# A change to a kernel

A Trainium2 kernel in raw Bass. Each change is traced through the code before it is run; then its result is given, and at the end why.

## The inputs

From the reference program:

~~~python
kernel_name = 'mk_xattn_ffn_d1_seqx_r2_7ed6f2'
~~~

The reference program's inputs, by name, type and shape:

~~~text
x: float32 [16, 224, 512]
ctx_1024: float32 [16, 750, 512]
L0_xattn_Wq: float32 [512, 512]
L0_xattn_Wk: float32 [512, 512]
L0_xattn_Wv: float32 [512, 512]
L0_xattn_Wo: float32 [512, 512]
L0_ffn_W_sw: float32 [512, 8]
L0_ffn_b_sw: float32 [8]
L0_ffn_W1: float32 [8, 512, 2048]
L0_ffn_b1: float32 [8, 2048]
L0_ffn_W2: float32 [8, 2048, 512]
L0_ffn_b2: float32 [8, 512]
~~~

## The kernel

This version passes the check below. Parts that the changes do not touch are left out, as marked.

~~~python
from contextlib import ExitStack
import concourse.bass as bass
from concourse import mybir
ALU = mybir.AluOpType
ACT = mybir.ActivationFunctionType
AX_X = mybir.AxisListType.X
F32 = mybir.dt.float32
F32R = mybir.dt.float32r
BF16 = mybir.dt.bfloat16
I32 = mybir.dt.int32
U32 = mybir.dt.uint32
P = 128
EPS = 1e-5
STRETCH = 2.0 ** 0.5 / 1.41421
NOWHERE = 65536.0
C_ID, C_LOW, C_ONE, C_BASE, C_RANK, C_TOK, C_END = 0, 128, 240, 352, 368, 384, 386
def wait_alone(eng, sem, count, settled):
    if not isinstance(count, int):
        count = eng.compute_val(count)
        eng.wait_ge(settled, 1)
    eng.wait_ge(sem, count)
def later(eng, sem, count):
    if not (isinstance(count, int) and count <= 0):
        eng.wait_ge(sem, count)
MID_LINKS = 36
class Links:
    def __init__(self, eng, sem):
        self.eng, self.sem, self.base, self.n = eng, sem, 0, 0
    def __call__(self, instruction):
        instruction.then_inc(self.sem, 1)
        self.n += 1
    def count(self):
        return self.base + self.n
    def done(self):
        self.eng.wait_ge(self.sem, self.count())
class Shapes:
    def __init__(self, x, ctx_t, w1, w2):
        self.B, self.L, self.D = x.shape
# ... lines 39 to 47 left out
        self.KC = self.D // P
# ... lines 49 to 52 left out
        self.ROW = 2 * self.D + 4
def attention_phase(nc, sh, x, ctx_t, wk_t, wv_t, wq_t, wo_t, w_sw, b_sw, consts, slots, loads, out):
    B, L, D, S, KC, G, NS, TP, NT = sh.B, sh.L, sh.D, sh.S, sh.KC, sh.G, sh.NS, sh.TP, sh.NT
    SP, HALF, HD, ROW, E, CAP, T = sh.SP, sh.HALF, sh.HD, sh.ROW, sh.E, sh.CAP, sh.T
    NI = G * NS
    SCALE = float(HD) ** -0.5
    KQ = 12 * 16
    CLEARS = 8
    with ExitStack() as ctx:
        def sb(name, shape, dt=F32):
            return ctx.enter_context(nc.sbuf_tensor(name, shape, dt))
        def sem(name):
            return ctx.enter_context(nc.semaphore(name))
        ps_s = ctx.enter_context(nc.psum_tensor("ps_scores", [P, 2, 2, 512], F32))
        ps_o = ctx.enter_context(nc.psum_tensor("ps_o", [P, 512], F32))
        ps_a = ctx.enter_context(nc.psum_tensor("ps_a", [P, 512], F32))
        ps_b = ctx.enter_context(nc.psum_tensor("ps_b", [P, 512], F32))
        ps_c = ctx.enter_context(nc.psum_tensor("ps_c", [P, 512], F32))
        w_hl = {n: sb(f"w{n}_hl", [P, 2, KC, D], F32R) for n in "kvqo"}
# ... lines 72 to 90 left out
        x_res = x_res_all[0:TP]
        rows_all = sb("rows", [P, NT, ROW])
        rows = rows_all[0:TP]
        xn2 = sb("xn2", [TP, NT, D])
        st1 = sb("st1", [TP, NT, 6])
# ... lines 96 to 106 left out
        hot = sb("hot", [TP, NT, E])
        hot16 = sb("hot16", [TP, NT, E], BF16)
        sgp = sb("sgp", [TP, NT, E])
        sgn = sb("sgn", [TP, NT, E])
        prb = sb("prb", [TP, NT, E])
        posb = sb("posb", [TP, NT, E])
        eoff = sb("eoff", [TP, NT, E])
        cum = sb("cum", [TP, E])
        red = sb("red", [TP, 12, NT])
        slot_i = sb("slot_i", [TP, NT], I32)
        drop_i = sb("drop_i", [TP, NT], I32)
        cst_in, router_in = sem("cst_in"), sem("router_in")
        wk_in = [sem(f"wk_in{k}") for k in range(KC)]
        w_in = [None] + [sem(f"w_in{i}") for i in (1, 2, 3)]
        raw_in = [sem(f"raw_in{k}") for k in range(4)]
        x_in_s = sem("x_in_s")
        xres_in = sem("xres_in")
        kst_in = [sem("kst_in0"), sem("kst_in1")]
        qst_in = sem("qst_in")
        sent = sem("sent")
        k_proj, v_proj, q_proj = sem("k_proj"), sem("v_proj"), sem("q_proj")
        xn_turned, wo_out, x2_turned = sem("xn_turned"), sem("wo_out"), sem("x2_turned")
        logits_out, pos_out = sem("logits_out"), sem("pos_out")
        scores_out, pv_out = sem("scores_out"), sem("pv_out")
        w_hi, w_lo = sem("w_hi"), sem("w_lo")
        ctx_hi, ctx_lo, first_hi = sem("ctx_hi"), sem("ctx_lo"), sem("first_hi")
        k_hi, k_lo, q_hi, q_lo = sem("k_hi"), sem("k_lo"), sem("q_hi"), sem("q_lo")
# ... lines 134 to 136 left out
        router_sig = sem("router_sig")
        prep, mhalf_set = sem("prep"), sem("mhalf_set")
        loads_ready = sem("loads_ready")
        counts_read = sem("counts_read")
        cleared = sem("cleared")
        var1_ready, var2_ready = sem("var1_ready"), sem("var2_ready")
        rstd1_ready, rstd2_ready = sem("rstd1_ready"), sem("rstd2_ready")
# ... lines 144 to 147 left out
        three = ((0, 0), (0, 1), (1, 0))
        w_order = (("k", wk_t), ("v", wv_t), ("q", wq_t), ("o", wo_t))
        def as_weights(t, dims):
            return t.rearrange(f"p {dims} -> p ({dims})")[:, 0:KC * D].rearrange("p (c d) -> p c d", d=D)
        w_tmp = (v_sb[:, 0:4, :], as_weights(probs[:], "a b c"), as_weights(rows_all[:], "a b"),
                 as_weights(probs[:], "a b c"))
        K_BUF, Q_BUF = (0, 0, 1, 0), 1
        def ctx_raw(k):
            return raw[:, k, :] if k < 2 else (x_in_all, x_res_all)[k - 2][:].rearrange("p i d -> p (i d)")[:, 0:S]
        def k_bank(g, h):
            return ((ps_a, ps_b), (ps_b, ps_c), (ps_b, ps_a), (ps_c, ps_a))[g][h]
        def o_out(g):
            return ps_o if g < G - 1 else ps_c
        def v_bank(t):
            return (ps_b, ps_c, ps_a, ps_a, ps_b, ps_c)[t]
        turn_bank, q_bank = (ps_b, ps_c), (ps_a, ps_b)
        x2_bank = (ps_a, ps_c)
        o_bank = (ps_c, ps_a)
        def hold(eng, s, count):
            wait_alone(eng, s, count, mhalf_set)
        def after(eng, s, count):
            if not (isinstance(count, int) and count <= 0):
                hold(eng, s, count)
        def x_rows(b):
            return x[b].rearrange("(i p) d -> p i d", p=TP)
        block = ctx.enter_context(nc.Block())
        @block.sync
        def _(sp):
            for k in range(KC):
                sp.dma_start(ctx_raw(k), ctx_t[0, k]).then_inc(raw_in[k], 16)
                sp.dma_start(w_tmp[0][:, k, :], wk_t[:, k, :]).then_inc(wk_in[k], 16)
            sp.dma_start(w_tmp[1], wv_t).then_inc(w_in[1], 16)
            sp.dma_start(cst[:], consts).then_inc(cst_in, 16)
            sp.dma_start(w_tmp[2], wq_t).then_inc(w_in[2], 16)
            hold(sp, ctx_lo, 3)
            sp.dma_start(x_in, x_rows(0)).then_inc(x_in_s, 16)
            hold(sp, w_lo, KC + 1)
            sp.dma_start(w_tmp[3], wo_t).then_inc(w_in[3], 16)
            sp.dma_start(sw_raw[:], w_sw).then_inc(router_in, 16)
            sp.dma_start(bsw[:], b_sw.partition_broadcast(TP)[:, None, :].broadcast_to([TP, NT, E])).then_inc(router_in, 16)
            def stack_k(b, g, heads=range(4)):
                if 0 in heads:
                    hold(sp, k_lo, 8 * b + 2 * g + 2)
                    after(sp, scores_out, NI * b + NS * (g - 1))
                for j in heads:
                    for s, part in enumerate((0, 0, 1)):
                        sp.dma_start(k_st[32 * s:32 * s + 32, g % 2, j, :].bitcast(F32),
                                     kq_hl[32 * j:32 * j + 32, K_BUF[g], part, 0:S].bitcast(F32)).then_inc(kst_in[g % 2], 16)
            def stack_q(b):
                hold(sp, q_lo, 2 * b + 2)
                after(sp, scores_out, NI * b)
                for j in range(4):
                    for s, part in enumerate((0, 1, 0)):
                        sp.dma_start(q_st[32 * s:32 * s + 32, j, :, :].rearrange("p g l -> p (g l)").bitcast(F32),
                                     kq_hl[32 * j:32 * j + 32, Q_BUF, part, :].bitcast(F32)).then_inc(qst_in, 16)
            def body(b, last=False, first=False):
                if first:
                    stack_k(b, 0)
                    stack_q(b)
                else:
                    stack_q(b)
                    stack_k(b, 0)
                if not last:
                    hold(sp, ctx_lo, 4 * b + 3)
                    hold(sp, xn_turned, 2 * b + 2)
                    sp.dma_start(x_in, x_rows(b + 1)).then_inc(x_in_s, 16)
                    for k in (0, 1):
                        hold(sp, ctx_lo, 4 * b + k + 1)
                        sp.dma_start(ctx_raw(k), ctx_t[b + 1, k]).then_inc(raw_in[k], 16)
                if not first:
                    hold(sp, x2_ready, 2 * b)
                if not last:
                    hold(sp, ctx_lo, 4 * b + 4)
                    sp.dma_start(ctx_raw(3), ctx_t[b + 1, 3]).then_inc(raw_in[3], 16)
                stack_k(b, 1)
                stack_k(b, 2)
                stack_k(b, 3, (0, 1))
                if not last:
                    hold(sp, xn_turned, 2 * b + 4)
                    sp.dma_start(ctx_raw(2), ctx_t[b + 1, 2]).then_inc(raw_in[2], 16)
                stack_k(b, 3, (2, 3))
                if not last:
                    hold(sp, ctx_lo, 4 * b + 8)
                sp.dma_start(x_res, x_rows(b)).then_inc(xres_in, 16)
# ... lines 232 to 236 left out
        def _(pool):
            link = Links(pool, pool_link)
            nc.gpsimd.memset(mhalf[:], -0.5).then_inc(mhalf_set, 1)
            def split_hi(b):
                first = isinstance(b, int) and b == 0
                for k in range(2 if first else 0, KC):
                    hold(pool, raw_in[k], 16 * (b + 1))
                    if k == 0:
                        after(pool, k_proj, 8 * b)
                    nc.gpsimd.tensor_copy(ctx_hl[:, 0, k, :], ctx_raw(k)).then_inc(ctx_hi, 2 if first else 1)
            def inverse_std(ready, done, mv, var, rstd, n):
                hold(pool, ready, n + 1)
                link(nc.gpsimd.tensor_scalar(var[:], mv[:, :, 1], EPS, None, ALU.add))
                hold(pool, pool_link, link.count())
                nc.gpsimd.tensor_tensor(rstd[:], var[:], mhalf[:], ALU.pow).then_inc(done, 1)
            def scatter(r):
                hold(pool, rows_ready, r + 1)
                hold(pool, sent, 64 * r + 16 * CLEARS)
                for i in range(NT):
                    nc.gpsimd.indirect_dma_start(
                        out=slots, out_offset=bass.IndirectOffsetOnAxis(ap=slot_i[:, i:i + 1].bitcast(U32), axis=0),
                        in_=rows[:, i, :], in_offset=None, bounds_check=T - 1, oob_is_err=False).then_inc(sent, 16)
                for i in range(NT):
                    nc.gpsimd.indirect_dma_start(
                        out=out, out_offset=bass.IndirectOffsetOnAxis(ap=drop_i[:, i:i + 1].bitcast(U32), axis=0),
                        in_=xn2[:, i, :], in_offset=None, bounds_check=T - 1, oob_is_err=False).then_inc(sent, 16)
            def clear(parts):
                hold(pool, cleared, 2)
                n = T // TP // CLEARS
                for q in parts:
                    dst = slots[q * n * TP:(q + 1) * n * TP, :].rearrange("(i p) c -> p i c", p=TP)
                    pool.dma_start(dst, rows[:, 0:1, :].broadcast_to([TP, n, ROW])).then_inc(sent, 16)
            split_hi(0)
            hold(pool, mhalf_set, 1)
            inverse_std(var1_ready, rstd1_ready, mv1, var1, rstd1, 0)
            def body(b, first=False, last=False):
                if not first:
                    inverse_std(var2_ready, rstd2_ready, mv2, var2, rstd2, b - 1)
                if first:
                    hold(pool, kst_in[0], KQ)
                    clear(range(3))
                if not last:
                    inverse_std(var1_ready, rstd1_ready, mv1, var1, rstd1, b + 1)
                if first:
                    hold(pool, kst_in[1], KQ)
                    clear(range(3, 4))
                if not last:
                    split_hi(b + 1)
                if first:
                    clear(range(4, CLEARS))
                if not first:
                    scatter(b - 1)
            body(0, first=True)
            assert link.n == 2
            with pool.Fori(1, B - 1) as b:
                link.base, link.n = 2 * b, 0
                body(b)
            link.base, link.n = 2 * (B - 1), 0
            body(B - 1, last=True)
            inverse_std(var2_ready, rstd2_ready, mv2, var2, rstd2, B - 1)
            scatter(B - 1)
            hold(pool, sent, 64 * B + 16 * CLEARS)
        @block.scalar
        def _(act):
            for k in range(KC):
                act.wait_ge(wk_in[k], 16)
                nc.scalar.copy(w_hl["k"][:, 0, k], w_tmp[0][:, k, :]).then_inc(w_hi, 1)
            def weights(n):
                act.wait_ge(w_in[n], 16)
                nc.scalar.copy(w_hl[w_order[n][0]][:, 0], w_tmp[n]).then_inc(w_hi, 1)
            weights(1)
            def k_split(b, g, h):
                if h == 0:
                    if g == 0:
                        later(act, kst_in[1], KQ * 2 * b)
                    elif g == 1:
                        act.wait_ge(kst_in[0], KQ * (2 * b + 1))
                    elif g == 2:
                        act.wait_ge(qst_in, KQ * (b + 1))
                    else:
                        act.wait_ge(kst_in[1], KQ * (2 * b + 1))
                act.wait_ge(k_proj, 8 * b + 2 * g + h + 1)
                bank = k_bank(g, h)
                nc.scalar.copy(kq_hl[:, K_BUF[g], 0, h * HALF:(h + 1) * HALF], bank[:, h:h + HALF]).then_inc(k_hi, 1)
            def turned(b, i, source, done, sem_in):
                act.wait_ge(sem_in, 2 * b + i + 1)
                dst = tok_hl[:, 0, :, i * TP:(i + 1) * TP]
                nc.scalar.copy(dst, source[:, 0:KC * TP].rearrange("p (c t) -> p c t", t=TP)).then_inc(done, 1)
            def values(b, t):
                act.wait_ge(v_proj, NS * b + t + 1)
                nc.scalar.copy(v_sb[0:SP, t, :], v_bank(t)[0:SP, :]).then_inc(v_ready, 1)
            def queries(b, i):
                act.wait_ge(q_proj, 2 * b + i + 1)
                if i == 0 and not (isinstance(b, int) and b == 0):
                    act.wait_ge(kst_in[0], KQ * 2 * b)
                nc.scalar.activation(kq_hl[:, Q_BUF, 0, 2 * L * i:2 * L * (i + 1)], q_bank[i][:, 0:2 * L],
                                     ACT.Copy, scale=SCALE).then_inc(q_hi, 1)
            def sigmoid(b, i):
                act.wait_ge(scores_out, NI * b + i + 1)
                nc.scalar.activation(probs[0:SP, i % 3].rearrange("p (a h) l -> p a (h l)", a=2),
                                     ps_s[0:SP, i % 2, :, 0:2 * L], ACT.Sigmoid).then_inc(probs_ready, 1)
            def attended(b, g):
                act.wait_ge(pv_out, NI * b + NS * (g + 1))
                nc.scalar.copy(o_hl[:, 0, g, :], o_out(g)[:, 0:L]).then_inc(o_hi, 1)
            def router(r):
                act.wait_ge(z_ready, r + 1)
                nc.scalar.activation(sgp[:], zed[:], ACT.Sigmoid).then_inc(router_sig, 1)
                nc.scalar.activation(sgn[:], zed[:], ACT.Sigmoid, scale=-1.0).then_inc(router_sig, 1)
            def body(b, first=False, last=False):
                if first:
                    k_split(b, 0, 0)
                k_split(b, 0, 1)
                if first:
                    weights(2)
                for t in (0, 1, 2):
                    values(b, t)
                if first:
                    for i in range(NT):
                        turned(0, i, turn_bank[i], xnt_hi, xn_turned)
                    for i in range(2):
                        queries(0, i)
                    weights(3)
                k_split(b, 1, 0)
                k_split(b, 1, 1)
                for t in (3, 4, 5):
                    values(b, t)
                if first:
                    act.wait_ge(w_lo, KC + 3)
                for i in range(NI):
                    sigmoid(b, i)
                    if i in (2, 5, 8, 11):
                        k_split(b, 2 + i // 6, (i // 3) % 2)
                    if i in (7, 13, 19):
                        attended(b, i // 6 - 1)
                    if not first and i in (0, 1):
                        turned(b - 1, i, x2_bank[i], x2t_hi, x2_turned)
                    if not first and i == 9:
                        router(b - 1)
                    if not last and i == 11:
                        turned(b + 1, 0, turn_bank[0], xnt_hi, xn_turned)
                        turned(b + 1, 1, turn_bank[1], xnt_hi, xn_turned)
                    if not last and i in (15, 17):
                        queries(b + 1, i // 17)
                if not last:
                    k_split(b + 1, 0, 0)
                attended(b, G - 1)
            body(0, first=True)
            with act.Fori(1, B - 1) as b:
                body(b)
            body(B - 1, last=True)
            turned(B - 1, 0, ps_c, x2t_hi, x2_turned)
            turned(B - 1, 1, ps_b, x2t_hi, x2_turned)
            router(B - 1)
        @block.vector
        def _(dve):
            v = nc.vector
            link = Links(dve, dve_link)
            def less(dst, whole, hi, scale=None):
                if scale is None:
                    return v.tensor_tensor(dst, whole, hi.bitcast(F32), ALU.subtract)
                return v.scalar_tensor_tensor(out=dst, in0=whole, scalar=scale, in1=hi.bitcast(F32),
                                              op0=ALU.mult, op1=ALU.subtract)
            v.memset(cum[:], 0.0).then_inc(counts_read, 1)
            def split_lo(b, chunks=range(KC)):
                for k in chunks:
                    dve.wait_ge(ctx_hi, 4 * b + k + 1)
                    less(ctx_hl[:, 1, k, :], ctx_raw(k), ctx_hl[:, 0, k, :]).then_inc(ctx_lo, 1)
            def norm_stats(src, st, mv, ready, waits=()):
                for s, c in waits:
# ... lines 406 to 415 left out
            def norm1_stats(b):
                norm_stats(lambda i: x_in[:, i, :], st1, mv1, var1_ready, ((x_in_s, 16 * (b + 1)),))
            def norm1(b):
                dve.wait_ge(rstd1_ready, b + 1)
                for i in range(NT):
                    v.tensor_scalar(x_in[:, i, :], x_in[:, i, :], mv1[:, i, 0:1], rstd1[:, i:i + 1],
                                    ALU.subtract, ALU.mult).then_inc(xn_ready, 1)
            def k_split(b, g, h):
                dve.wait_ge(k_hi, 8 * b + 2 * g + h + 1)
                cols = slice(h * HALF, (h + 1) * HALF)
                less(kq_hl[:, K_BUF[g], 1, cols], k_bank(g, h)[:, h:h + HALF],
                     kq_hl[:, K_BUF[g], 0, cols]).then_inc(k_lo, 1)
            def turned(b, i, source, ready, done):
                dve.wait_ge(ready, 2 * b + i + 1)
                cols = slice(i * TP, (i + 1) * TP)
                less(tok_hl[:, 1, :, cols], source[:, 0:KC * TP].rearrange("p (c t) -> p c t", t=TP),
                     tok_hl[:, 0, :, cols]).then_inc(done, 1)
            def queries(b, i):
                dve.wait_ge(q_hi, 2 * b + i + 1)
                cols = slice(2 * L * i, 2 * L * (i + 1))
                less(kq_hl[:, Q_BUF, 1, cols], q_bank[i][:, 0:2 * L], kq_hl[:, Q_BUF, 0, cols], SCALE).then_inc(q_lo, 1)
            def attended(b, g):
                dve.wait_ge(o_hi, G * b + g + 1)
                less(o_hl[:, 1, g, :], o_out(g)[:, 0:L], o_hl[:, 0, g, :]).then_inc(o_lo, 1)
            def residual(r, i, banks=o_bank):
                if i == 0:
                    dve.wait_ge(sent, 64 * r + 16 * CLEARS)
                    dve.wait_ge(xres_in, 16 * (r + 1))
                dve.wait_ge(wo_out, 2 * r + i + 1)
                v.tensor_tensor(rows[:, i, D:2 * D], banks[i][0:TP, 0:D], x_res[:, i, :],
                                ALU.add).then_inc(x2_ready, 1)
            def norm2_stats(r):
                norm_stats(lambda i: rows[:, i, D:2 * D], st2, mv2, var2_ready, ((x2_ready, 2 * r + 2),))
            def norm2(r):
                dve.wait_ge(rstd2_ready, r + 1)
                for i in range(NT):
                    v.tensor_scalar(xn2[:, i, :], rows[:, i, D:2 * D], mv2[:, i, 0:1], rstd2[:, i:i + 1],
                                    ALU.subtract, ALU.mult).then_inc(xn2_ready, 1)
            def wide(t, n=E):
                return t[:, :, None].broadcast_to([TP, NT, n])
# ... lines 456 to 477 left out
            def scale_tokens(r):
# ... lines 479 to 495 left out
                for i in range(NT):
                    link(v.tensor_scalar(rows[:, i, 0:D], xn2[:, i, :], factor[:, i:i + 1], None, ALU.mult))
            def place_tokens(r, bank):
                dve.wait_ge(pos_out, r + 1)
# ... lines 500 to 502 left out
                dve.wait_ge(counts_read, r + 1)
                link(v.tensor_tensor(posb[:], before, cum[:, None, :].broadcast_to([TP, NT, E]), ALU.add))
                link(v.tensor_tensor(eoff[:], hot[:], base, ALU.mult))
                link.done()
# ... lines 507 to 511 left out
                link.done()
                link(v.tensor_scalar(spare, pos, float(CAP), NOWHERE, ALU.is_ge, ALU.mult))
                link(v.tensor_scalar(kept, pos, float(CAP), NOWHERE, ALU.is_lt, ALU.mult))
                link(v.tensor_tensor(place, pos, eslot, ALU.add))
                link.done()
                link(v.tensor_tensor(slot_i[:], place, spare, ALU.add))
                link(v.tensor_tensor(drop_i[:], token, kept, ALU.add))
                link(v.tensor_copy(rows[:, :, 2 * D].bitcast(I32), token))
                link(v.tensor_scalar(token, token, float(L), None, ALU.add))
                link(v.tensor_tensor(xn2[:, 0, :], rows[:, 0, 0:D], rows[:, 0, D:2 * D], ALU.add))
                link.done()
                v.tensor_tensor(xn2[:, 1, :], rows[:, 1, 0:D], rows[:, 1, D:2 * D], ALU.add).then_inc(rows_ready, 1)
            for k in range(KC):
                if k < 2:
                    dve.wait_ge(raw_in[k], 16)
                    v.tensor_copy(ctx_hl[:, 0, k, :], ctx_raw(k)).then_inc(first_hi, 1)
                    dve.wait_ge(first_hi, k + 1)
                else:
                    dve.wait_ge(ctx_hi, 2 * (k - 1))
                less(ctx_hl[:, 1, k, :], ctx_raw(k), ctx_hl[:, 0, k, :]).then_inc(ctx_lo, 1)
                dve.wait_ge(w_hi, k + 1)
                less(w_hl["k"][:, 1, k], w_tmp[0][:, k, :], w_hl["k"][:, 0, k]).then_inc(w_lo, 1)
            dve.wait_ge(w_hi, KC + 1)
            less(w_hl["v"][:, 1], w_tmp[1], w_hl["v"][:, 0]).then_inc(w_lo, 1)
            def query_weights():
                dve.wait_ge(w_hi, KC + 2)
                less(w_hl["q"][:, 1], w_tmp[2], w_hl["q"][:, 0]).then_inc(w_lo, 1)
            def zero_rows():
                dve.wait_ge(w_lo, KC + 2)
                v.memset(rows[:, 0, 0:2 * D], 0.0).then_inc(cleared, 1)
                v.memset(rows[:, 0, 2 * D:ROW].bitcast(I32), int(NOWHERE)).then_inc(cleared, 1)
                v.memset(rows[:, 1, 2 * D:ROW].bitcast(I32), 0).then_inc(prep, 1)
            def last_tables():
                dve.wait_ge(w_hi, KC + 3)
                less(w_hl["o"][:, 1], w_tmp[3], w_hl["o"][:, 0]).then_inc(w_lo, 1)
                dve.wait_ge(cst_in, 16)
                dve.wait_ge(router_in, 32)
                v.memset(sw_hl[:].bitcast(I32), 0).then_inc(prep, 1)
                dve.wait_ge(prep, 2)
                v.tensor_copy(sw_hl[:, :, 0:E], sw_raw[:]).then_inc(prep, 1)
                dve.wait_ge(prep, 3)
                less(sw_hl[:, :, E:2 * E], sw_raw[:], sw_hl[:, :, 0:E]).then_inc(prep, 1)
                v.tensor_copy(low16[:], cst[0:TP, C_LOW:C_LOW + TP]).then_inc(prep, 1)
                v.tensor_copy(one16[:], cst[0:TP, C_ONE:C_ONE + TP]).then_inc(prep, 1)
            def body(b, first=False, last=False):
                if first:
                    k_split(b, 0, 0)
                k_split(b, 0, 1)
                if not first:
                    residual(b - 1, 0)
                    residual(b - 1, 1)
                    norm2_stats(b - 1)
                    norm2(b - 1)
                else:
                    query_weights()
                    norm1_stats(0)
                    norm1(0)
                    zero_rows()
                    for i in range(NT):
                        turned(0, i, turn_bank[i], xnt_hi, xnt_lo)
                    for i in range(2):
                        queries(0, i)
                if first:
                    last_tables()
                k_split(b, 1, 0)
                k_split(b, 1, 1)
                if not last:
                    norm1_stats(b + 1)
                    norm1(b + 1)
                if not first:
                    turned(b - 1, 0, x2_bank[0], x2t_hi, x2t_lo)
                k_split(b, 2, 0)
                if not first:
                    turned(b - 1, 1, x2_bank[1], x2t_hi, x2t_lo)
                k_split(b, 2, 1)
                attended(b, 0)
                if not first:
                    choose(b - 1, ps_b)
                k_split(b, 3, 0)
                k_split(b, 3, 1)
                if not last:
                    turned(b + 1, 0, turn_bank[0], xnt_hi, xnt_lo)
                    turned(b + 1, 1, turn_bank[1], xnt_hi, xnt_lo)
                attended(b, 1)
                if not first:
                    scale_tokens(b - 1)
                if not last:
                    split_lo(b + 1, (0, 1))
                    queries(b + 1, 0)
                    split_lo(b + 1, (2, 3))
                    queries(b + 1, 1)
                attended(b, 2)
                if not first:
                    place_tokens(b - 1, ps_b)
                if not last:
                    k_split(b + 1, 0, 0)
                attended(b, 3)
            body(0, first=True)
            start = link.n
            with dve.Fori(1, B - 1) as b:
                link.base, link.n = start + MID_LINKS * (b - 1), 0
                body(b)
                assert link.n == MID_LINKS, link.n
            link.base, link.n = start + MID_LINKS * (B - 2), 0
            body(B - 1, last=True)
            residual(B - 1, 0, (ps_b, ps_a))
            residual(B - 1, 1, (ps_b, ps_a))
# ... lines 619 to 625 left out
            dve.wait_ge(counts_read, B + 1)
            v.tensor_copy(loads[:], cum[0:1, :]).then_inc(loads_ready, 1)
            dve.wait_ge(loads_ready, 1)
        @block.tensor
        def _(pe):
            mm = nc.tensor.matmul
            def project_k(b, g, h, part=None):
                bank = k_bank(g, h)
                chunks = range(KC) if part is None else ((0,), (1,), (2, 3))[part]
                for k in chunks:
                    if g == 0 and h == 0:
                        pe.wait_ge(ctx_lo, 4 * b + k + 1)
                        if isinstance(b, int) and b == 0:
                            pe.wait_ge(w_lo, k + 1)
                    for n, (a, c) in enumerate(three):
                        last = mm(bank[:, 0:HALF + 1], w_hl["k"][:, a, k, g * P:(g + 1) * P],
                                  ctx_hl[:, c, k, h * (HALF - 1):h * (HALF - 1) + HALF + 1],
                                  start=(k == 0 and n == 0), stop=(k == KC - 1 and n == 2))
                if part in (None, 2):
                    last.then_inc(k_proj, 1)
            def project_v(b, t):
                for k in range(KC):
                    for n, (a, c) in enumerate(three):
                        last = mm(v_bank(t)[0:SP, :], ctx_hl[:, a, k, t * SP:(t + 1) * SP], w_hl["v"][:, c, k, :],
                                  start=(k == 0 and n == 0), stop=(k == KC - 1 and n == 2))
                last.then_inc(v_proj, 1)
            def project_q(b, i, parts=(0, 1)):
                for part in parts:
                    g = 2 * i + part
                    for k in range(KC):
                        for n, (a, c) in enumerate(three):
                            last = mm(q_bank[i][:, part * L:(part + 1) * L], w_hl["q"][:, a, k, g * P:(g + 1) * P],
                                      tok_hl[:, c, k, :], start=(k == 0 and n == 0), stop=(k == KC - 1 and n == 2))
                if 1 in parts:
                    last.then_inc(q_proj, 1)
            def project_o(r, i, bank):
                for g in range(G):
                    for n, (a, c) in enumerate(three):
                        last = mm(bank[0:TP, :], o_hl[:, a, g, i * TP:(i + 1) * TP], w_hl["o"][:, c, g, :],
                                  start=(g == 0 and n == 0), stop=(g == G - 1 and n == 2))
                last.then_inc(wo_out, 1)
            def turn(src, i, bank, done):
                for k in range(KC):
                    last = nc.tensor.transpose(bank[:, k * TP:(k + 1) * TP], src[:, i, k * P:(k + 1) * P], ident)
                last.then_inc(done, 1)
            def scores(b, i):
                g, t = divmod(i, NS)
                if t == 0:
                    pe.wait_ge(kst_in[g % 2], KQ * (2 * b + g // 2 + 1))
                if i == 0:
                    pe.wait_ge(qst_in, KQ * (b + 1))
                later(pe, probs_ready, NI * b + i - 1)
                for j in range(4):
# ... lines 679 to 681 left out
                last.then_inc(scores_out, 1)
            def attend(b, i, last=False):
                g, t = divmod(i, NS)
                if i == 0:
                    pe.wait_ge(v_ready, NS * (b + 1))
                if t == 0:
                    if g < G - 1:
                        later(pe, o_lo, G * b + g)
                    elif last:
                        pe.wait_ge(k_lo, 8 * b + 7)
                pe.wait_ge(probs_ready, NI * b + i + 1)
                for j in range(4):
                    h = 4 * g + j
                    done = mm(o_out(g)[HD * j:HD * (j + 1), 0:L], v_sb[0:SP, t, HD * h:HD * (h + 1)],
                              probs[0:SP, i % 3, j, :], start=(t == 0), stop=(t == NS - 1))
                done.then_inc(pv_out, 1)
            def route(r, bank):
                pe.wait_ge(x2t_lo, 2 * r + 2)
                for i in range(NT):
                    for k in range(KC):
                        for a in (0, 1):
                            last = mm(bank[0:TP, i * P:(i + 1) * P], tok_hl[:, a, k, i * TP:(i + 1) * TP],
                                      sw_hl[:, k, :], start=(k == 0 and a == 0), stop=(k == KC - 1 and a == 1))
                last.then_inc(logits_out, 1)
            def count(r, bank):
                pe.wait_ge(hot_ready, r + 1)
                bank = bank[:, 2 * L:512]
                mm(bank[0:TP, 0:E], low16[:], hot16[:, 0, :], start=True, stop=True)
                mm(bank[0:TP, E:2 * E], low16[:], hot16[:, 1, :], start=True, stop=False)
                mm(bank[0:TP, E:2 * E], one16[:], hot16[:, 0, :], start=False, stop=True)
                mm(bank[0:TP, 2 * E:3 * E], one16[:], hot16[:, 0, :], start=True, stop=False)
                mm(bank[0:TP, 2 * E:3 * E], one16[:], hot16[:, 1, :], start=False, stop=True).then_inc(pos_out, 1)
            def body(b, first=False, last=False):
                if first:
                    project_k(b, 0, 0)
                else:
                    pe.wait_ge(q_lo, 2 * b + 2)
                    pe.wait_ge(counts_read, b)
                project_k(b, 0, 1)
                if not first:
                    pe.wait_ge(o_lo, G * b)
                    project_o(b - 1, 0, o_bank[0])
                    pe.wait_ge(k_lo, 8 * b + 1)
                    project_o(b - 1, 1, o_bank[1])
                else:
                    pe.wait_ge(w_lo, KC + 1)
                pe.wait_ge(k_lo, 8 * b + 2)
                project_v(b, 0)
                if not first:
                    pe.wait_ge(x2_ready, 2 * b - 1)
                project_v(b, 1)
                if not first:
                    pe.wait_ge(x2_ready, 2 * b)
                project_v(b, 2)
                if first:
                    pe.wait_ge(cst_in, 16)
                    for i in range(NT):
                        pe.wait_ge(xn_ready, i + 1)
                        pe.wait_ge(v_ready, 1 + i)
                        turn(x_in, i, turn_bank[i], xn_turned)
                    pe.wait_ge(w_lo, KC + 2)
                    pe.wait_ge(v_ready, 3)
                    pe.wait_ge(xnt_lo, 2)
                    project_q(0, 0)
                    project_q(0, 1)
                    pe.wait_ge(q_lo, 2)
                pe.wait_ge(v_ready, NS * b + 1)
                project_k(b, 1, 0)
                pe.wait_ge(v_ready, NS * b + 2)
                project_k(b, 1, 1)
                pe.wait_ge(v_ready, NS * b + 3)
                project_v(b, 3)
                pe.wait_ge(k_lo, 8 * b + 3)
# ... lines 755 to 798 left out
                        count(b - 1, ps_b)
                    if not last:
                        if 14 <= i < 18:
                            project_q(b + 1, (i - 14) // 2, (i % 2,))
                    if i >= 2:
                        attend(b, i - 2, last)
                if not last:
                    pe.wait_ge(q_lo, 2 * b + 3)
                    project_k(b + 1, 0, 0)
                attend(b, NI - 2)
                attend(b, NI - 1)
            body(0, first=True)
            pe.wait_ge(w_lo, KC + 3)
            pe.wait_ge(prep, 6)
            with pe.Fori(1, B - 1) as b:
                body(b)
            body(B - 1, last=True)
            r = B - 1
            pe.wait_ge(k_lo, 8 * B)
            pe.wait_ge(o_lo, G * B)
            project_o(r, 0, ps_b)
            project_o(r, 1, ps_a)
            pe.wait_ge(xn2_ready, 2 * r + 1)
            turn(xn2, 0, ps_c, x2_turned)
            pe.wait_ge(xn2_ready, 2 * r + 2)
# ... lines 824 to 826 left out
def expert_phase(nc, sh, w1, w2, b1, b2, consts, slots, loads, out):
    D, KC, TP, ROW, E, CAP, T, CH, FC = sh.D, sh.KC, sh.TP, sh.ROW, sh.E, sh.CAP, sh.T, sh.CH, sh.FC
    NST = CAP // TP
    NF = FC // P
    FT = CH * NF
    with ExitStack() as ctx:
        def sb(name, shape, dt=F32):
            return ctx.enter_context(nc.sbuf_tensor(name, shape, dt))
        def sem(name):
            return ctx.enter_context(nc.semaphore(name))
        ps_y = ctx.enter_context(nc.psum_tensor("ps_y", [P, 4, 512], F32))
        ps_h = ctx.enter_context(nc.psum_tensor("ps_h", [P, 4, 512], F32))
# ... lines 839 to 866 left out
        def hold(eng, s, count):
            wait_alone(eng, s, count, b1_scaled)
        def after(eng, s, count):
            if not (isinstance(count, int) and count <= 0):
                hold(eng, s, count)
        block = ctx.enter_context(nc.Block())
        def slot_rows(e):
            return slots.rearrange("(e i p) c -> e p i c", e=E, p=TP)[e]
        @block.sync
        def _(sp):
            def load_chunk(e, c):
                if not (isinstance(e, int) and e == 0 and c < 4):
                    hold(sp, w1_lo, CH * e + c - 3)
                    hold(sp, w2_lo, CH * e + c - 3)
                sp.dma_start(w1_raw[:, c % 4], w1[e, c]).then_inc(w1_in[c % 4], 16)
                sp.dma_start(w2_raw[:, c % 4], w2[e, c]).then_inc(w2_in[c % 4], 16)
            def load_slots(e):
                after(sp, xs_turned, KC * e)
                sp.dma_start(xs_in[:], slot_rows(e)[:, :, 0:D]).then_inc(xs_in_s, 16)
            def load_residual(e):
                after(sp, res_ready, 2 * e)
                sp.dma_start(res[:], slot_rows(e)[:, :, D:ROW]).then_inc(res_in, 16)
                sp.dma_start(b2_sb[:, 0, :], b2[e].partition_broadcast(TP)).then_inc(b2_in, 16)
            load_slots(0)
            sp.dma_start(idt[:], consts[0:TP, C_ID:C_ID + TP]).then_inc(cst_in, 16)
            sp.dma_start(b1_sb[:], b1).then_inc(cst_in, 16)
            for c in range(4):
                load_chunk(0, c)
            load_residual(0)
            def body(e, last=False):
                for c in range(4, CH):
                    load_chunk(e, c)
                    if c == 5 and not last:
                        load_slots(e + 1)
                if not last:
                    for c in range(4):
                        load_chunk(e + 1, c)
                    load_residual(e + 1)
            with sp.Fori(0, E - 1) as e:
                body(e)
            body(E - 1, last=True)
        @block.gpsimd
        def _(pool):
            def store(e):
                for i in range(NST):
                    hold(pool, y_ready, NST * e + i + 1)
                    pool.indirect_dma_start(
                        out=out, out_offset=bass.IndirectOffsetOnAxis(ap=tok[:, i:i + 1].bitcast(U32), axis=0),
                        in_=y_sb[:, i, :], in_offset=None, bounds_check=T - 1, oob_is_err=False).then_inc(stored, 16)
            def body(e, first=False):
                if not first:
                    store(e - 1)
                hold(pool, res_in, 16 * (e + 1))
                hold(pool, b2_in, 16 * (e + 1))
                if not first:
                    hold(pool, stored, 16 * NST * e)
                nc.gpsimd.tensor_copy(tok[:], res[:, :, D].bitcast(I32)).then_inc(res_ready, 1)
                nc.gpsimd.tensor_tensor(res_b[:], res[:, :, 0:D], b2_sb[:, 0:1, :].broadcast_to([TP, NST, D]),
                                        ALU.add).then_inc(res_ready, 1)
            body(0, first=True)
            with pool.Fori(1, E) as e:
                body(e)
            store(E - 1)
            hold(pool, stored, 16 * NST * E)
        @block.scalar
        def _(act):
            act.wait_ge(cst_in, 32)
            nc.scalar.activation(b1s[:], b1_sb[:], ACT.Copy, scale=STRETCH).then_inc(b1_scaled, 1)
            act.wait_ge(b1_scaled, 1)
            def split_w1(e, c):
                act.wait_ge(w1_in[c % 4], 16 * (2 * e + c // 4 + 1))
                if not (isinstance(e, int) and e == 0 and c < 2):
                    act.wait_ge(h_out, FT * e + NF * (c - 1))
                nc.scalar.copy(w1_hl[:, c % 2, 0], w1_raw[:, c % 4]).then_inc(w1_hi, 1)
            def split_w2(e, c):
                act.wait_ge(w2_in[c % 4], 16 * (2 * e + c // 4 + 1))
                if not (isinstance(e, int) and e == 0 and c < 2):
                    act.wait_ge(y_chunk, CH * e + c - 1)
                nc.scalar.copy(w2_hl[:, c % 2, 0], w2_raw[:, c % 4]).then_inc(w2_hi, 1)
            def split_slots(e):
                for k in range(KC):
                    act.wait_ge(xs_turned, KC * e + k + 1)
                    nc.scalar.copy(xs_hl[:, 0, k, :], ps_h[:, k, 0:CAP]).then_inc(xs_hi, 1)
            def gelu(e, f):
                act.wait_ge(h_out, FT * e + f + 1)
                if not (isinstance(e, int) and e == 0 and f < 2):
                    act.wait_ge(h_lo, FT * e + f - 1)
                nc.scalar.activation(hid[:, f % 2, :], ps_h[:, f % 4, 0:CAP], ACT.Gelu,
                                     bias=b1s[:, e, f:f + 1],
                                     scale=STRETCH).then_inc(gelu_done, 1)
            def body(e, last=False):
                for c in range(CH):
                    if not (last and c == CH - 1):
                        split_w1(e + (c + 1) // CH, (c + 1) % CH)
                    for f in (NF * c, NF * c + 1):
                        gelu(e, f)
                    if c == CH - 1 and not last:
                        split_slots(e + 1)
                    if not (last and c == CH - 1):
                        split_w2(e + (c + 1) // CH, (c + 1) % CH)
            split_w1(0, 0)
            split_slots(0)
            split_w2(0, 0)
            body(0)
            with act.Fori(1, E - 1) as e:
                body(e)
            body(E - 1, last=True)
        @block.vector
        def _(dve):
            v = nc.vector
            def less(dst, whole, hi):
                return v.tensor_tensor(dst, whole, hi.bitcast(F32), ALU.subtract)
            def split_w1(e, c):
                dve.wait_ge(w1_hi, CH * e + c + 1)
                less(w1_hl[:, c % 2, 1], w1_raw[:, c % 4], w1_hl[:, c % 2, 0]).then_inc(w1_lo, 1)
            def split_w2(e, c):
                dve.wait_ge(w2_hi, CH * e + c + 1)
                less(w2_hl[:, c % 2, 1], w2_raw[:, c % 4], w2_hl[:, c % 2, 0]).then_inc(w2_lo, 1)
            def split_slots(e):
                for k in range(KC):
                    dve.wait_ge(xs_hi, KC * e + k + 1)
                    less(xs_hl[:, 1, k, :], ps_h[:, k, 0:CAP], xs_hl[:, 0, k, :]).then_inc(xs_lo, 1)
            def split_hidden(e, f):
                dve.wait_ge(gelu_done, FT * e + f + 1)
                if not (isinstance(e, int) and e == 0 and f < 4):
                    dve.wait_ge(y_chunk, CH * e + f // 2 - 1)
                v.tensor_copy(hid_hl[:, f % 4, 0, :], hid[:, f % 2, :]).then_inc(h_hi, 1)
                dve.wait_ge(h_hi, FT * e + f + 1)
                less(hid_hl[:, f % 4, 1, :], hid[:, f % 2, :], hid_hl[:, f % 4, 0, :]).then_inc(h_lo, 1)
            def results(e):
                dve.wait_ge(y_chunk, CH * (e + 1))
                dve.wait_ge(res_ready, 2 * e + 2)
                for i in range(NST):
                    v.scalar_tensor_tensor(out=y_sb[:, i, :], in0=ps_y[0:TP, i, :], scalar=1.0 / STRETCH,
                                           in1=res_b[:, i, :], op0=ALU.mult, op1=ALU.add).then_inc(y_ready, 1)
            def body(e, first=False, last=False):
                for c in range(CH):
                    if not (last and c == CH - 1):
                        split_w1(e + (c + 1) // CH, (c + 1) % CH)
                    for f in (NF * c, NF * c + 1):
                        split_hidden(e, f)
                    if c == 0 and not first:
                        results(e - 1)
                    if c == CH - 1 and not last:
                        split_slots(e + 1)
                    if not (last and c == CH - 1):
                        split_w2(e + (c + 1) // CH, (c + 1) % CH)
            v.memset(ps_y[0:TP], 0.0).then_inc(y_cleared, 1)
            split_w1(0, 0)
            split_slots(0)
            split_w2(0, 0)
            body(0, first=True)
            with dve.Fori(1, E - 1) as e:
                body(e)
            body(E - 1, last=True)
            results(E - 1)
        @block.tensor
        def _(pe):
# ... lines 1025 to 1061 left out
            def arm(e, tiles, last):
# ... lines 1063 to 1072 left out
                outputs(e, CH - 1, tiles)
            def body(e, last=False):
                load = pe.value_load(loads[0:1, bass.ds(e, 1)])
                with pe.If(load <= TP):
                    arm(e, 1, last)
                with pe.Else():
                    with pe.If(load <= 3 * TP):
                        arm(e, 3, last)
                    with pe.Else():
                        arm(e, NST, last)
# ... lines 1083 to 1090 left out
def cross_attention_experts(nc, x, ctx_t, wq_t, wk_t, wv_t, wo_t, w_sw, b_sw, w1, b1, w2, b2, consts, out):
    sh = Shapes(x, ctx_t, w1, w2)
    slots = nc.dram_tensor("slots", (sh.T, sh.ROW), F32, kind="Internal").ap()
    out_rows = out.rearrange("b l d -> (b l) d")
    with nc.sbuf_tensor("loads", [1, sh.E], I32) as loads:
        attention_phase(nc, sh, x, ctx_t, wk_t, wv_t, wq_t, wo_t, w_sw, b_sw, consts, slots, loads, out_rows)
        expert_phase(nc, sh, w1, w2, b1, b2, consts, slots, loads, out_rows)
def _constants(tokens_per_tile, experts, capacity):
# ... lines 1099 to 1104 left out
    c[:, C_BASE:C_BASE + 2 * experts] = np.tile(np.arange(experts) * capacity, 2)
    c[:, C_RANK:C_RANK + 2 * experts] = np.tile(experts - np.arange(experts), 2)
# ... lines 1107 to 1109 left out
def kernel(x, ctx_1024, L0_xattn_Wq, L0_xattn_Wk, L0_xattn_Wv, L0_xattn_Wo, L0_ffn_W_sw, L0_ffn_b_sw,
# ... lines 1111 to 1114 left out
    B, L, D = x.shape
    S = ctx_1024.shape[1]
    E, _, F = L0_ffn_W1.shape
    KC, CH = D // P, F // 256
    def columns(w):
        return np.asarray(w).T.reshape(KC, P, -1).transpose(1, 0, 2)
# ... lines 1121 to 1135 left out
    ins = {n: nc.dram_tensor(n, a.shape, mybir.dt.from_np(a.dtype), kind="ExternalInput").ap() for n, a in arrays.items()}
    out = nc.dram_tensor("out", (B, L, D), F32, kind="ExternalOutput").ap()
# ... lines 1138 to 1141 left out
~~~

## The check

Each version is built for the chip and then run in the instruction-level simulator with its race detector on. The run must end, and the outputs must be finite and agree with the reference within bounds. A version can fail by a data race, a semaphore race, a deadlock, NaN or inf, wrong values, a read of memory that it has not written, or a refusal by the build. The simulator fills memory that was never written with NaN and refuses most reads of bytes that still belong to an earlier tile.

## Change 1, to the kernel above

~~~diff
--- before.py
+++ after.py
@@ -116,8 +116,7 @@
         slot_i = sb("slot_i", [TP, NT], I32)
         drop_i = sb("drop_i", [TP, NT], I32)
         cst_in, router_in = sem("cst_in"), sem("router_in")
-        wk_in = [sem(f"wk_in{k}") for k in range(KC)]
-        w_in = [None] + [sem(f"w_in{i}") for i in (1, 2, 3)]
+        w_in = [sem(f"w_in{i}") for i in range(4)]
         raw_in = [sem(f"raw_in{k}") for k in range(4)]
         x_in_s = sem("x_in_s")
         xres_in = sem("xres_in")
@@ -173,15 +172,15 @@
         block = ctx.enter_context(nc.Block())
         @block.sync
         def _(sp):
+            sp.dma_start(w_tmp[0], wk_t).then_inc(w_in[0], 16)
             for k in range(KC):
                 sp.dma_start(ctx_raw(k), ctx_t[0, k]).then_inc(raw_in[k], 16)
-                sp.dma_start(w_tmp[0][:, k, :], wk_t[:, k, :]).then_inc(wk_in[k], 16)
             sp.dma_start(w_tmp[1], wv_t).then_inc(w_in[1], 16)
             sp.dma_start(cst[:], consts).then_inc(cst_in, 16)
             sp.dma_start(w_tmp[2], wq_t).then_inc(w_in[2], 16)
             hold(sp, ctx_lo, 3)
             sp.dma_start(x_in, x_rows(0)).then_inc(x_in_s, 16)
-            hold(sp, w_lo, KC + 1)
+            hold(sp, w_lo, 2)
             sp.dma_start(w_tmp[3], wo_t).then_inc(w_in[3], 16)
             sp.dma_start(sw_raw[:], w_sw).then_inc(router_in, 16)
             sp.dma_start(bsw[:], b_sw.partition_broadcast(TP)[:, None, :].broadcast_to([TP, NT, E])).then_inc(router_in, 16)
@@ -279,11 +278,11 @@
                     inverse_std(var1_ready, rstd1_ready, mv1, var1, rstd1, b + 1)
                 if first:
                     hold(pool, kst_in[1], KQ)
-                    clear(range(3, 4))
+                    clear(range(3, 5))
                 if not last:
                     split_hi(b + 1)
                 if first:
-                    clear(range(4, CLEARS))
+                    clear(range(5, CLEARS))
                 if not first:
                     scatter(b - 1)
             body(0, first=True)
@@ -298,13 +297,11 @@
             hold(pool, sent, 64 * B + 16 * CLEARS)
         @block.scalar
         def _(act):
-            for k in range(KC):
-                act.wait_ge(wk_in[k], 16)
-                nc.scalar.copy(w_hl["k"][:, 0, k], w_tmp[0][:, k, :]).then_inc(w_hi, 1)
             def weights(n):
                 act.wait_ge(w_in[n], 16)
                 nc.scalar.copy(w_hl[w_order[n][0]][:, 0], w_tmp[n]).then_inc(w_hi, 1)
-            weights(1)
+            for n in range(3):
+                weights(n)
             def k_split(b, g, h):
                 if h == 0:
                     if g == 0:
@@ -346,8 +343,6 @@
                 if first:
                     k_split(b, 0, 0)
                 k_split(b, 0, 1)
-                if first:
-                    weights(2)
                 for t in (0, 1, 2):
                     values(b, t)
                 if first:
@@ -361,7 +356,7 @@
                 for t in (3, 4, 5):
                     values(b, t)
                 if first:
-                    act.wait_ge(w_lo, KC + 3)
+                    act.wait_ge(w_lo, 4)
                 for i in range(NI):
                     sigmoid(b, i)
                     if i in (2, 5, 8, 11):
@@ -521,6 +516,8 @@
                 link(v.tensor_tensor(xn2[:, 0, :], rows[:, 0, 0:D], rows[:, 0, D:2 * D], ALU.add))
                 link.done()
                 v.tensor_tensor(xn2[:, 1, :], rows[:, 1, 0:D], rows[:, 1, D:2 * D], ALU.add).then_inc(rows_ready, 1)
+            dve.wait_ge(w_hi, 1)
+            less(w_hl["k"][:, 1], w_tmp[0], w_hl["k"][:, 0]).then_inc(w_lo, 1)
             for k in range(KC):
                 if k < 2:
                     dve.wait_ge(raw_in[k], 16)
@@ -529,20 +526,16 @@
                 else:
                     dve.wait_ge(ctx_hi, 2 * (k - 1))
                 less(ctx_hl[:, 1, k, :], ctx_raw(k), ctx_hl[:, 0, k, :]).then_inc(ctx_lo, 1)
-                dve.wait_ge(w_hi, k + 1)
-                less(w_hl["k"][:, 1, k], w_tmp[0][:, k, :], w_hl["k"][:, 0, k]).then_inc(w_lo, 1)
-            dve.wait_ge(w_hi, KC + 1)
-            less(w_hl["v"][:, 1], w_tmp[1], w_hl["v"][:, 0]).then_inc(w_lo, 1)
-            def query_weights():
-                dve.wait_ge(w_hi, KC + 2)
-                less(w_hl["q"][:, 1], w_tmp[2], w_hl["q"][:, 0]).then_inc(w_lo, 1)
-            def zero_rows():
-                dve.wait_ge(w_lo, KC + 2)
-                v.memset(rows[:, 0, 0:2 * D], 0.0).then_inc(cleared, 1)
-                v.memset(rows[:, 0, 2 * D:ROW].bitcast(I32), int(NOWHERE)).then_inc(cleared, 1)
-                v.memset(rows[:, 1, 2 * D:ROW].bitcast(I32), 0).then_inc(prep, 1)
+            for n in (1, 2):
+                name = w_order[n][0]
+                dve.wait_ge(w_hi, n + 1)
+                less(w_hl[name][:, 1], w_tmp[n], w_hl[name][:, 0]).then_inc(w_lo, 1)
+            dve.wait_ge(w_lo, 3)
+            v.memset(rows[:, 0, 0:2 * D], 0.0).then_inc(cleared, 1)
+            v.memset(rows[:, 0, 2 * D:ROW].bitcast(I32), int(NOWHERE)).then_inc(cleared, 1)
+            v.memset(rows[:, 1, 2 * D:ROW].bitcast(I32), 0).then_inc(prep, 1)
             def last_tables():
-                dve.wait_ge(w_hi, KC + 3)
+                dve.wait_ge(w_hi, 4)
                 less(w_hl["o"][:, 1], w_tmp[3], w_hl["o"][:, 0]).then_inc(w_lo, 1)
                 dve.wait_ge(cst_in, 16)
                 dve.wait_ge(router_in, 32)
@@ -563,10 +556,8 @@
                     norm2_stats(b - 1)
                     norm2(b - 1)
                 else:
-                    query_weights()
                     norm1_stats(0)
                     norm1(0)
-                    zero_rows()
                     for i in range(NT):
                         turned(0, i, turn_bank[i], xnt_hi, xnt_lo)
                     for i in range(2):
@@ -635,8 +626,6 @@
                 for k in chunks:
                     if g == 0 and h == 0:
                         pe.wait_ge(ctx_lo, 4 * b + k + 1)
-                        if isinstance(b, int) and b == 0:
-                            pe.wait_ge(w_lo, k + 1)
                     for n, (a, c) in enumerate(three):
                         last = mm(bank[:, 0:HALF + 1], w_hl["k"][:, a, k, g * P:(g + 1) * P],
                                   ctx_hl[:, c, k, h * (HALF - 1):h * (HALF - 1) + HALF + 1],
@@ -713,6 +702,7 @@
                 mm(bank[0:TP, 2 * E:3 * E], one16[:], hot16[:, 1, :], start=False, stop=True).then_inc(pos_out, 1)
             def body(b, first=False, last=False):
                 if first:
+                    pe.wait_ge(w_lo, 1)
                     project_k(b, 0, 0)
                 else:
                     pe.wait_ge(q_lo, 2 * b + 2)
@@ -724,7 +714,7 @@
                     pe.wait_ge(k_lo, 8 * b + 1)
                     project_o(b - 1, 1, o_bank[1])
                 else:
-                    pe.wait_ge(w_lo, KC + 1)
+                    pe.wait_ge(w_lo, 2)
                 pe.wait_ge(k_lo, 8 * b + 2)
                 project_v(b, 0)
                 if not first:
@@ -739,7 +729,7 @@
                         pe.wait_ge(xn_ready, i + 1)
                         pe.wait_ge(v_ready, 1 + i)
                         turn(x_in, i, turn_bank[i], xn_turned)
-                    pe.wait_ge(w_lo, KC + 2)
+                    pe.wait_ge(w_lo, 3)
                     pe.wait_ge(v_ready, 3)
                     pe.wait_ge(xnt_lo, 2)
                     project_q(0, 0)
@@ -808,7 +798,7 @@
                 attend(b, NI - 2)
                 attend(b, NI - 1)
             body(0, first=True)
-            pe.wait_ge(w_lo, KC + 3)
+            pe.wait_ge(w_lo, 4)
             pe.wait_ge(prep, 6)
             with pe.Fori(1, B - 1) as b:
                 body(b)
~~~

### Trace

1. The hunks in order.
 - Semaphores: `wk_in[0..3]` go; `w_in` becomes four semaphores, index 0 included.
 - sync: one DMA of all `wk_t` into `w_tmp[0]` comes first, with `w_in[0]` += 16. The hold before `w_tmp[3]` becomes `w_lo` 2.
 - gpsimd: `clear(range(3, 5))` and `clear(range(5, CLEARS))` change where clear 4 is issued.
 - scalar: `weights(0)`, `weights(1)` and `weights(2)` run at the start. The later `weights(2)` goes. The wait before the sigmoids becomes `w_lo` 4.
 - vector: one subtraction for k runs before the context loop. The v and q subtractions and the three memsets of `rows` run after it. `last_tables` waits for `w_hi` 4. `query_weights` and `zero_rows` go.
 - tensor: the per-chunk `w_lo` waits go and `pe.wait_ge(w_lo, 1)` stands before the first `project_k`. Later waits become 2, 3 and 4.

2. Names and count of `w_in`. `weights(n)` uses `w_in[n]` for n = 0..3. The sync engine increments each once by 16 (k, v, q, o), and each wait is for 16. No printed line still names `wk_in`, `query_weights` or `zero_rows`. One DMA per semaphore means 16 is the full count, and the Trainium skill's DMA page says only the full count means all the data landed. This closes.

3. Shapes. `w_tmp[0]` is `v_sb[:, 0:4, :]`, and `w_hl["k"][:, 0]` is [128, KC, D]. The old code wrote `w_tmp[0][:, k, :]` for k below KC and indexed `wk_t[:, k, :]`, so both are three-dimensional. `as_weights` gives D = 512 with KC = 4, since `v_bank(t)[0:SP, :]` of 512 columns is copied to a row of `v_sb` of width D. The new copy and subtraction have a partition dimension and two free dimensions, in SBUF, on engines that read and write SBUF. The operand dtypes are those of the old per-chunk slices. Legal.

4. Recount `w_hi`. ACT increments: k to 1, v to 2, q to 3, o to 4. Vector waits: 1 before k; in the loop `n + 1` is 2 for v and 3 for q; 4 in `last_tables`. Each wait names the copy whose output the next `less` reads. Only ACT increments it, and each value comes from one known copy.

5. Recount `w_lo`. Vector increments: k 1, v 2, q 3, o 4. The old numbers were KC for k, then KC+1 = 5, KC+2 = 6, KC+3 = 7. Mapped: sync 5 to 2, ACT 7 to 4, PE 5 to 2, 6 to 3, 7 to 4. Each old wait keeps its meaning. The per-chunk PE waits were for k + 1 up to 4, and the wait for 1 now covers the whole matrix, as the single instruction increments on completion. `project_k(0, 0, 1)` follows in PE order.

6. Does the k staging in `v_sb` get overwritten while it is still read? `values(0, t)` writes `v_sb[0:SP, t, :]` from ACT after `v_proj` t+1. PE issues `project_v(0, 0)` only after `pe.wait_ge(w_lo, 2)`. `w_lo` 2 implies the k subtraction finished at 1, and that one waited for `w_hi` 1, so ACT's own read is done too. The chain is ACT copy, `w_hi`, vector, `w_lo`, PE, `v_proj`, ACT. Closed for t = 0 through 3; t = 4 and 5 lie outside the staging.

7. `probs` holds v, then o, then probabilities. The DMA of `wo_t` follows `hold(sp, w_lo, 2)`: the v subtraction has read, and ACT's v copy completed before it (`w_hi` 2). The sigmoids write `probs` after `act.wait_ge(w_lo, 4)`, which comes after the subtraction of o. Both readers of o are done. Nothing reads `probs` earlier.

8. `rows_all` holds q, then zeros. Could the memsets, moved earlier, cross the staging? The q DMA lands before ACT's `weights(2)`; the vector engine's `wait_ge(w_hi, 3)` puts ACT's read first; `dve.wait_ge(w_lo, 3)` puts its own read first. Then `rows[:, 0, 0:2 * D]`, `rows[:, 0, 2 * D:ROW]` and `rows[:, 1, 2 * D:ROW]` are written, three disjoint ranges. The staging spans 2048 of the 2 * 1028 = 2056 elements, so the overlap is real, but every access is ordered.

9. `prep` and `cleared`. `cleared` reaches 2 from the first two memsets; the pool holds 2. `prep`: rows memset 1, `sw_hl` memset 2, `sw_hl` copy 3, then the subtraction, `low16` and `one16` to 6. `wait_ge(prep, 2)`, 3 and PE's 6 are met as before.

10. Clears. 3 + 2 + 3 = 8 = CLEARS, with q = 0..2, 3..4, 5..7, so each block of `slots` is cleared once and `sent` gets 128. `scatter(0)` in body(1) holds 128 and writes `slots` only afterwards. `residual(0, 0)` waits for `sent` 128 before it writes `rows[:, 0, D:2 * D]`, so clear 4's read of row block 0 is over. For a middle trip b = 5, `residual(4, 0)` waits for 64 * 4 + 128 = 384. At the end, 64B + 128 is unchanged. Clear 4 still follows `hold(pool, cleared, 2)`, as `clear` has the hold inside.

11. Does a cycle form at the start? Sync issues the k, context, v, constants and q DMAs with no hold. ACT therefore passes `w_in[0..2]`. Vector passes `w_hi` 1, then `raw_in[0]`, `first_hi` 1, `raw_in[1]`, `first_hi` 2, then `ctx_hi` 2 and 4 from the pool's `split_hi(0)`, which needs only `raw_in[2]` and `raw_in[3]`. `ctx_lo` reaches 4, then `w_hi` 2 and 3 come from ACT, which waits on nothing from vector there. PE meets `w_lo` 1 and `ctx_lo` 1..4, raises `k_proj`, and ACT's `k_split` follows. Sync's `ctx_lo` 3 and `w_lo` 2 are both raised before any vector wait on sync's later DMAs (`x_in_s`). No cycle.

12. Later on: ACT reaches `weights(3)` after `queries(0, 1)`; sync issued that DMA after `w_lo` 2. Vector in `last_tables` needs `w_hi` 4, which ACT raises in `weights(3)`, and `cst_in` and `router_in` 32, whose DMAs are issued by sync before `stack_k`. The pool waits `kst_in[0]`, which needs `k_lo` 2, and vector does both k splits before `norm1_stats(0)`. The pool's `inverse_std(..., 0)` stands before body(0), so `rstd1_ready` is not blocked by the clears.

13. `x_in_all` staging: the DMA of `x_rows(0)` after `ctx_lo` 3 still follows vector's read of chunk 2, which itself waited for the pool's copy (`ctx_hi` 2). The context loop keeps its `raw_in`, `ctx_hi` and `ctx_lo` lines. PE's waits for PSUM banks (`k_lo`, `v_ready`, `xnt_lo`) keep their text, so an earlier q split opens no bank: `project_q(0, 0)` still has `v_ready` 3 and `xnt_lo` 2.

14. Values: the k split is the same element by element, in one piece. `project_k` reads both halves after `w_lo` 1.

15. Left-out lines (92 to 96 region, 755 to 798, 619 to 625) are not changed by the diff; the verdict rests on the printed ones.

16. Weighing: no fault was found. The riskiest new access is the earlier memset of `rows` over the q staging, closed by `dve.wait_ge(w_lo, 3)` together with `dve.wait_ge(w_hi, n + 1)`. Next is the single-piece k staging in `v_sb`, closed by `pe.wait_ge(w_lo, 2)`. The change looks like a consistent renumbering that costs overlap at the start, and a pass is forecast.

Verdict before the run: it passes the check (chance of passing: 96 in 100).

### Result

The version passed the check.

## Why change 1 passed

A near version deadlocked:

~~~text
DeadlockException: Deadlock detected!
simulate(): machine quiescent with 45 timeline(s) still parked — deadlock:
  core 0 I-1144: parked on SemWait { wait: SyncWait { sync_type: semaphore, id: 118, ant_name: Some("sent"), wait_mode: sem_ge_reg, wait_value: None, wait_reg: Some("DVE_tmp_1140") }, receive_overhead_ns: 11 }
  core 0 I-2204: parked on SemWait { wait: SyncWait { sync_type: semaphore, id: 157, ant_name: Some("x2_ready"), wait_mode: sem_ge_reg, wait_value: None, wait_reg: Some("PE_tmp_2201") }, receive_overhead_ns: 29 }
~~~

From that version to this one (the hunks that bear on the fault; 14 others are left out):

~~~diff
--- before.py
+++ after.py
@@ -270,5 +269,5 @@
             hold(pool, mhalf_set, 1)
             inverse_std(var1_ready, rstd1_ready, mv1, var1, rstd1, 0)
-            def body(b, first=False, second=False, last=False):
+            def body(b, first=False, last=False):
                 if not first:
                     inverse_std(var2_ready, rstd2_ready, mv2, var2, rstd2, b - 1)
@@ -280,22 +279,14 @@
                 if first:
                     hold(pool, kst_in[1], KQ)
-                    clear(range(3, 4))
-                if second:
-                    clear((5,))
-                    hold(pool, kst_in[1], KQ * 3)
-                    clear((6,))
+                    clear(range(3, 5))
                 if not last:
                     split_hi(b + 1)
                 if first:
-                    clear((4,))
-                if second:
-                    clear((7,))
+                    clear(range(5, CLEARS))
                 if not first:
                     scatter(b - 1)
             body(0, first=True)
             assert link.n == 2
-            body(1, second=True)
-            assert link.n == 4
-            with pool.Fori(2, B - 1) as b:
+            with pool.Fori(1, B - 1) as b:
                 link.base, link.n = 2 * b, 0
                 body(b)
~~~

`residual` waits `dve.wait_ge(sent, 64 * r + 16 * CLEARS)`, which is 128 for r = 0. All eight clears must therefore be issued before the pool waits on anything that follows that residual. Here they are: `clear(range(3))`, `clear(range(3, 5))` and `clear(range(5, CLEARS))` all stand under `if first:` in the pool's `body(0)`. That makes 3 + 2 + 3 = 8 clears, 128 increments. Only then does the next body start with `inverse_std(var2_ready, ...)`.

The near version issued three clears, then one, then `clear((4,))` in `body(0)`, so `sent` reached 5 * 16 = 80. Clears 5, 6 and 7 stood in `body(1, second=True)`, behind `inverse_std(var2_ready, ..., b - 1)`. `var2_ready` comes from `norm2_stats(0)`, after `residual(0, 0)`, which waits for 128. So the pool waits for vector and vector for the pool. The message shows the DVE side parked on `sent` and the PE side on `x2_ready`, likely `pe.wait_ge(x2_ready, 2 * b - 1)` at b = 1, since `residual` raises it. The pool's own wait is not in the printed part.

The rule, that a queue's wait holds back its later instructions, comes from the code and this message. The staged weights are ordered by the renumbered `w_hi` and `w_lo` waits.

The trace in hindsight. The forecast was right. Step 10 came closest: it counts 3 + 2 + 3 = 8 clears, 128 on `sent`, and names the wait in `residual(0, 0)`. It never set those clears against the pool's `var2_ready` hold at the head of the next body, and steps 11 and 12 tested cycles only at the start, so the closing line of the real risk was left unstated. The counts in steps 4, 5 and 9 recount correctly.

Step 15 is false in "Left-out lines (92 to 96 region": the marks say 72 to 90 and 96 to 106, so the lines between, such as `rows_all = sb("rows", [P, NT, ROW])`, are printed. No verdict step rested on left-out lines. The pass settles the doubt over the earlier memsets of `rows` in this simulator; a chip run is not run.

To carry over. When a change moves increments between loop trips on one queue, add up what each waiter needs and check that the queue issues that many before its own next wait on something the waiter produces only after that wait of its own.
